# A change to a kernel

A Trainium2 kernel in raw Bass. Each change is traced through the code before it is run; then its result is given, and at the end why.

## The inputs

The reference program's inputs, by name, type and shape:

~~~text
x: float32 [8, 512, 512]
ctx_1024: float32 [8, 512, 512]
g_xattn: float32 [1]
g_ffn: float32 [1]
L0_xattn_Wq: float32 [512, 512]
L0_xattn_bq: float32 [512]
L0_xattn_Wk: float32 [512, 512]
L0_xattn_bk: float32 [512]
L0_xattn_Wv: float32 [512, 512]
L0_xattn_bv: float32 [512]
L0_xattn_Wo: float32 [512, 512]
L0_xattn_bo: float32 [512]
L0_xattn_w1: float32 [64, 3]
L0_xattn_b1: float32 [64]
L0_xattn_w2: float32 [64, 64]
L0_xattn_b2: float32 [64]
L0_xattn_w3: float32 [1, 64]
L0_xattn_b3: float32 [1]
L0_ffn_w1: float32 [2048, 512]
L0_ffn_w2: float32 [512, 2048]
~~~

## The kernel

This version passes the check below. Parts that the changes do not touch are left out, as marked.

~~~python
import math
from contextlib import ExitStack
import concourse.bass as bass
from concourse import mybir
F32 = mybir.dt.float32
F16 = mybir.dt.float16
F8 = mybir.dt.float8e4
ALU = mybir.AluOpType
ACT = mybir.ActivationFunctionType
AX = mybir.AxisListType
P = 128
B, S, D = 8, 512, 512
H, DK = 16, 32
HID = 2048
DH = 64
T = S // P
C = D // P
KC = HID // P
NB = HID // S
G4 = P // DK
EPS = 1e-5
WSCALE = 64.0
QSCALE = 1.0 / math.sqrt(DK)
LOG_T_MIN, LOG_T_MAX = math.log(0.1), math.log(10.0)
SHIFT = 3 * DK
MAGIC = float(3 * 2 ** 22 + 0x6600)
# ... lines 27 to 43 stand in the diff
    def __add__(self, n):
        return Turn(self.step, self.first + n)
# ... lines 46 to 49 left out
class Waits:
# ... lines 51 to 59 left out
        if value.step not in self.fresh:
# ... lines 61 to 66 left out
    def stand(self):
        if self.turn is not None and self.fresh:
            self.eng.sem_inc(self.stood, 1)
# ... lines 70 to 79 stand in the diff
            uses += some(f"turn{t}", 2)
# ... lines 81 to 98 left out
def mm_use(i, stage, k=0):
    if isinstance(i, int) and not 1 <= i <= 6:
        n = STARTS[i] + USES[i][stage, k]
        return n % MM, n // MM
    n = STARTS[1] + USES[1][stage, k]
    return n % MM, (i - 1) * (USES_ALL // MM) + n // MM
def nth(b, per, k):
    return (b + 1) * per + k
class Chain:
    def __init__(self, waits, sem, per, b):
        self.waits, self.sem, self.per, self.base, self.n = waits, sem, per, nth(b, per, 0), 0
# ... lines 110 to 129 left out
def flamingo_kernel(nc, x, ctxT, g_xattn, g_ffn, WqT, bq, WkT, bk, WvT, bv, WoT, bo,
                    w1T, b1, w2T, b2, w3T, b3, f1T, f2T, out):
    with ExitStack() as ctx:
        def sb(name, shape, dt=F32):
            return ctx.enter_context(nc.sbuf_tensor(name, shape, dt))
        def sem(name):
            return ctx.enter_context(nc.semaphore(name))
        qst = [sb(f"qst{p}", [P, H, S], F16) for p in range(2)]
        kst = [sb(f"kst{p}", [P, H, S], F16) for p in range(2)]
        vbuf = [sb(f"vbuf{p}", [P, T, D]) for p in range(2)]
        w_hi = {n: sb(f"w{n}_hi", [P, C, D], F16) for n in "kvqo"}
        w_lo = {n: sb(f"w{n}_lo", [P, C, D], F16) for n in "kvqo"}
        f1 = sb("f1", [P, C, HID], F8)
        f2 = sb("f2", [P, KC, D], F8)
        region1 = sb("region1", [P, 2, T * S])
# ... lines 145 to 149 left out
        region2 = sb("region2", [P, 6, S])
# ... lines 151 to 162 left out
        xT = region4[:, :].bitcast(F16).rearrange("p (l c n) -> p l c n", l=2, c=C)
# ... lines 164 to 167 left out
        c_hi = sb("c_hi", [P, C, S], F16)
        c_lo = sb("c_lo", [P, C, S], F16)
        xres = sb("xres", [P, T, D])
# ... lines 171 to 178 stand in the diff
        ones16 = sb("ones16", [P, P], F16)
# ... lines 180 to 182 left out
        bqk = sb("bqk", [P, 2, C])
# ... lines 184 to 190 left out
        gates = sb("gates", [P, 2])
        tg = sb("tg", [P, 2])
# ... lines 193 to 196 left out
        whalf = sb("whalf", [P, 2, 2])
# ... lines 198 to 201 left out
        zwide = sb("zwide", [P, S // DK])
# ... lines 203 to 208 stand in the diff
        hid1 = sb("hid1", [DH, H])
# ... lines 210 to 228 left out
        mm_ps = b_ps + [o_ps, z_ps]
        mm_16 = [m[:, :].bitcast(F16).rearrange("p (c n) -> p c n", n=P) for m in mm_ps]
        small_in, bqk_in, ident_in = sem("small_in"), sem("bqk_in"), sem("ident_in")
# ... lines 232 to 238 stand in the diff
        qst_in, kst_in, mrow_in = sem("qst_in"), sem("kst_in"), sem("mrow_in")
# ... lines 240 to 246 stand in the diff
        per = {}
# ... lines 248 to 277 left out
        x_lo_done = per_batch("x_lo_done", T)
        c_half = per_batch("c_half", C)
        c_done = per_batch("c_done", C)
        qk_done = per_batch("qk_done", 2 * C)
        qk_lo_done = per_batch("qk_lo_done", 2 * C)
# ... lines 283 to 288 left out
        hq_done = per_batch("hq_done", T)
# ... lines 290 to 296 stand in the diff
            return range(first, first + dense[point])
        def set_tiles(i, s):
# ... lines 299 to 305 stand in the diff
            sp_waits = Waits(sp, stood)
            def at(b):
                return b if isinstance(b, int) else sp_waits.turn * b.step + b.first
            def load_x(b, n):
                if n < 2:
                    sp_waits.wait_ge(c_done, nth(b, C, C - 1 + n))
                else:
                    sp_waits.wait_ge(x_lo_done, nth(b, T, n - 1))
                t = X_ORDER[n]
                sp.dma_start(cin[:, n % 2, :], x[at(b), t * P:(t + 1) * P, :]).then_inc(x_in[n % 2], 16)
            def load_c(b, c):
                if c >= 2:
                    sp_waits.wait_ge(c_done, nth(b, C, c - 1))
                elif not (isinstance(b, int) and b == 1):
                    sp_waits.wait_ge(x_lo_done, nth(b - 1, T, 3 + c))
                else:
                    sp_waits.wait_ge(c_done, nth(0, C, c + 1))
                sp.dma_start(cin[:, c % 2, :], ctxT[at(b), c * P:(c + 1) * P, :]) \
                    .then_inc(c_in[c % 2], 16)
            def load_res(b):
                sp_waits.wait_ge(out_done, (b + 1) * 16 * T)
                sp.dma_start(xres[:, :, :], x[at(b)].rearrange("(t p) d -> p t d", p=P)).then_inc(res_in, 16)
# ... lines 328 to 365 stand in the diff
                    sp_waits.wait_ge(mm_free[bank_n], before + 1)
# ... lines 367 to 374 left out
            def load_w(n, wT):
                sp.dma_start(w_from[n].rearrange("p (c n) -> p c n", c=C),
                             wT.rearrange("(c p) n -> p c n", p=P)).then_inc(w_in[n], 16)
# ... lines 378 to 381 left out
            sp.dma_start(xin[:, :, :], x[0].rearrange("(t p) d -> p t d", p=P)).then_inc(x_first, 16)
# ... lines 383 to 393 stand in the diff
                sp.dma_start(b12[:, 0:1], b1.rearrange("(p o) -> p o", o=1)).then_inc(small_in, 16)
                sp.dma_start(b12[:, 1:2], b2.rearrange("(p o) -> p o", o=1)).then_inc(small_in, 16)
            for f in range(3):
                sp.dma_start(w1r[:, f, :], w1T[f].partition_broadcast(P)).then_inc(small_in, 16)
# ... lines 398 to 406 stand in the diff
        SMALL_LOADS = 10 * 16
        @block.gpsimd
        def _(pool):
            pool_waits = Waits(pool, stood)
# ... lines 411 to 423 left out
                               base=0, pattern=[[-1, P]], channel_multiplier=1).then_inc(ident_in, 1)
# ... lines 425 to 432 stand in the diff
                pool_waits.wait_ge(bias_in, 32)
                pool.tensor_scalar(bias_hi, bias_row, WSCALE, None, ALU.mult).then_inc(bias_step, 1)
# ... lines 435 to 442 left out
            def split_c(b, c):
                pool_waits.wait_ge(c_in[c % 2], b * (16 * C // 2) + 16 * (c // 2 + 1) - 16 * C // 2)
                pool_waits.stand()
# ... lines 446 to 451 stand in the diff
                pool_waits.wait_ge(y_scaled, nth(b, C, G + 1))
                pool_waits.stand()
                pool.tensor_copy(yT[:, 0, G, :], y32).then_inc(y_hi, 1)
                pool_waits.wait_ge(y_hi, nth(b, C, G + 1))
                pool.tensor_tensor(yT[:, 1, G, :], y32, yT[:, 0, G, :], ALU.subtract).then_inc(y_done, 1)
# ... lines 457 to 471 left out
            def split_x(b, n, source):
                half = x_split[X_ORDER[n]]
                pool_waits.wait_ge(x_norm, nth(b, T, n + 1))
                pool_waits.stand()
                pool.tensor_copy(half[:, 0, :], source(n)).then_inc(x_hi_done, 1)
                pool_waits.wait_ge(x_hi_done, nth(b, T, n + 1))
                pool.tensor_tensor(half[:, 1, :], source(n), half[:, 0, :], ALU.subtract).then_inc(x_lo_done, 1)
            def from_cin(n):
# ... lines 480 to 506 stand in the diff
                    pool_waits.wait_ge(mm_free[bank_n], before + 1)
# ... lines 508 to 531 stand in the diff
                    inverse_deviation(i - 1, mv2, mv2_done, var2_eps, rstd2, rstd2_done)
# ... lines 533 to 538 stand in the diff
            act_waits = Waits(act, stood)
            def weight_hi(n, name):
                act_waits.wait_ge(w_in[name], 16)
# ... lines 542 to 557 stand in the diff
                n, t = k // T, k % T
                act_waits.wait_ge(a_max, nth(b, H * T, k + 1))
# ... lines 560 to 577 left out
            def body(i, par):
                has_a, has_b, has_p = stages(i)
                for s in range(SETS):
                    for g in range(G4):
                        if has_b:
                            second_exp(i - 1, s, g)
                        if has_a and g - 1 in set_tiles(i, s):
# ... lines 585 to 592 stand in the diff
                def qk_out(n, stage):
                    kq = 1 if n < C else 0
                    bank_n, before = mm_use(i, stage, n % C)
# ... lines 596 to 603 stand in the diff
                        .then_inc(qk_done, 1)
# ... lines 605 to 608 left out
                for n in range(C):
                    tiles_a(n)
                    if has_p:
# ... lines 612 to 638 stand in the diff
                        qk_out(C + n, "Q")
                    for t in range(1, T, 2) if has_b and n == 1 else ():
                        bank_n, before = mm_use(i, "xq", t)
# ... lines 642 to 647 stand in the diff
                    nc.scalar.activation(hid[:, :], mm_ps[bank_n][0:DH, 0:H], ACT.Gelu,
                                         bias=b12[:, n:n + 1]).then_inc(mm_free[bank_n], 1)
# ... lines 650 to 689 left out
        def _(dve):
# ... lines 691 to 701 left out
            def weight_lo(n, name):
                dve_waits.wait_ge(w_hi_done, n + 1)
                vec.scalar_tensor_tensor(out=w_lo[name][:, :, :].rearrange("p c n -> p (c n)"),
                                         in0=w_from[name], scalar=WSCALE,
                                         in1=w_hi[name][:, :, :].rearrange("p c n -> p (c n)"),
                                         op0=ALU.mult, op1=ALU.subtract).then_inc(w_lo_done, 1)
# ... lines 708 to 859 left out
            def result(i, t):
                bank_n, before = mm_use(i, f"down{t}")
                dve_waits.wait_ge(mm_full[bank_n], before + 1)
# ... lines 863 to 872 stand in the diff
                dve_waits.wait_ge(mm_free[bank_n], before + 1)
                if k == 0:
                    vec.tensor_scalar(s1_127[:, :], wmean[:, 0:1], 1.0 / 127.0, None, ALU.mult)
                else:
# ... lines 877 to 899 stand in the diff
            dve_waits.wait_ge(setup_tanh, 1)
            vec.tensor_scalar(tg_w[:, :], tg[:, 0:1], 1.0 / WSCALE, None, ALU.mult).then_inc(setup_dve, 1)
# ... lines 902 to 924 stand in the diff
                for n in range(C):
# ... lines 926 to 933 stand in the diff
                    tiles_a(C + t)
# ... lines 935 to 938 left out
                if has_b:
                    c.link(residual_stat(i, T - 1))
                    dve_waits.stand()
# ... lines 942 to 952 stand in the diff
                        norm_residual(i - 1, c)
                    if has_b and t == 1:
                        quantise_x(i - 1, c)
                for n in range(C):
                    tiles_a(C + 2 * T + n)
                    if has_b and n == 1:
# ... lines 959 to 964 stand in the diff
# ... lines 965 to 984 left out
        def _(pe):
            pe_waits = Waits(pe, stood)
            mat = nc.tensor.matmul
            def take(i, stage, k=0):
                bank_n, before = mm_use(i, stage, k)
                if not (isinstance(before, int) and before == 0):
                    pe_waits.wait_ge(mm_free[bank_n], before)
                return bank_n
            def drained(i, stage, k=0):
                bank_n, before = mm_use(i, stage, k)
                pe_waits.wait_ge(mm_free[bank_n], before + 1)
            def split_product(bank_n, left, right, tiles=(), bias=None):
                tiles = list(tiles)
# ... lines 998 to 1006 stand in the diff
                    ins = mat(mm_ps[bank_n][:, :], ones16[:, :], bias16[:, bias, :], start=False, stop=True)
                ins.then_inc(mm_full[bank_n], 1)
            def rested(i, has_p, banks):
# ... lines 1010 to 1018 stand in the diff
                slot, t = slot_of(k // T), k % T
                pe_waits.wait_ge(a_exp, nth(b, H * T, k + 1 - A_BANKS))
                mat(a_ps[k % A_BANKS][:, :], qst[par][0:SHIFT, slot, t * P:(t + 1) * P], kst[par][0:SHIFT, slot, :],
                    start=True, stop=True).then_inc(a_full, 1)
# ... lines 1023 to 1040 left out
            def denominators(b, s):
# ... lines 1042 to 1046 left out
                              start=k == 0, stop=k == T - 1)
# ... lines 1048 to 1053 stand in the diff
                if has_b:
                    pe_waits.wait_ge(mrow_in, i * 16)
                    rested(i, has_p, b_ps)
                for s in range(SETS):
# ... lines 1058 to 1072 stand in the diff
                def tiles_a(point):
                    return [lambda k=k: score_a(i, par, k) for k in dense_tiles(i, point)] if has_a else []
# ... lines 1075 to 1081 stand in the diff
                        pe_waits.wait_ge(w_lo_done, 1)
                c_parts = [lambda c, n, x=x: x[:, c, n] for x in (c_hi, c_lo)]
# ... lines 1084 to 1095 left out
                for t in range(T):
                    if has_b:
                        split_product(take(i, "W", t),
                                      [lambda c, l=l: yT[:, l, c, t * P:(t + 1) * P] for l in range(2)],
# ... lines 1100 to 1106 stand in the diff
                        for l in range(2):
                            for c in range(C):
# ... lines 1109 to 1130 stand in the diff
                        split_product(take(i, "Q", n), [lambda c, w=w: w["q"][:, c, cols] for w in (w_hi, w_lo)],
                                      [lambda c, l=l: xT[:, l, c, :] for l in range(2)], tiles_a(C + 2 * T + n))
# ... lines 1133 to 1139 stand in the diff
                            bank_n = take(i, "xq", t)
# ... lines 1141 to 1163 left out
                def down(t):
# ... lines 1165 to 1170 left out
                    ins.then_inc(mm_full[bank_n], 1)
# ... lines 1172 to 1177 stand in the diff
                    if has_b:
# ... lines 1179 to 1182 left out
                            up(t + 2)
# ... lines 1184 to 1190 stand in the diff
                        nc.tensor.transpose(mm_ps[bank_n][0:H * T, 0:P], nmax[:, :, :].rearrange("p h t -> p (h t)"),
# ... lines 1192 to 1239 left out
~~~

## The check

Each version is built for the chip and then run in the instruction-level simulator with its race detector on. The run must end, and the outputs must be finite and agree with the reference within bounds. A version can fail by a data race, a semaphore race, a deadlock, NaN or inf, wrong values, a read of memory that it has not written, or a refusal by the build. The simulator fills memory that was never written with NaN and refuses most reads of bytes that still belong to an earlier tile.

## Change 1, to the kernel above

~~~diff
--- before.py
+++ after.py
@@ -27,17 +27,22 @@
 OFFSET = 1536.0
 SETS = C * T
 A_PLAN = (40, (2, 2, 2, 2, 1, 1, 1, 1, 1, 1, 1, 1, 2, 2, 2, 2))
+A_PLAN_0 = (28, (3, 3, 3, 3, 0, 0, 0, 0, 3, 3, 3, 3, 3, 3, 3, 3))
+A_HEAD = 4
 A_PLAN_7 = (48, (2, 2, 2, 2, 2, 2, 2, 2, 0, 0, 0, 0, 0, 0, 0, 0))
 X_ORDER = (2, 3, 0, 1)
 X_STATS_AT = (8, 13)
 NORM_AT = ((0, 3), (1, 0), (1, 2))
 A_BANKS, E_SLOTS, E_LATE, S_LATE = 4, 3, 1, 2
-assert all(sets + sum(dense) == H * T for sets, dense in (A_PLAN, A_PLAN_7))
+assert all(sets + sum(dense) == H * T for sets, dense in (A_PLAN_0, A_PLAN, A_PLAN_7))
 LINKS_NORM, LINKS_W, LINKS_M, LINKS_F = 3 * C, 6, 11, 5 * T
 LOWEST = -3.0e38
 BIAS_STEPS = 6
-F_STEPS = 6
-SETUP_STEPS = G4 + 7
+SETUP_STEPS = G4 + 6
+MAGNITUDES_AT = {0: 2, 1: 3, 2: 6, 3: 4, 5: 5, 6: 7}
+SCALES_AT = {4: 0, 9: 1}
+TERNARY_AT = {11: 6, 13: 4, 15: 5}
+POOL_CHUNKS, DVE_CHUNKS = (0, 1, 2, 3, 7), (6, 4, 5)
 class Turn:
     def __init__(self, step, first):
         self.step, self.first = step, first
@@ -70,10 +75,13 @@
 def bank_uses(setup, has_p, has_b, has_a):
     def some(stage, count, present=True):
         return [(stage, k) for k in range(count)] if present else []
-    uses = some("S", 1, setup == 0) + some("K", C, has_p) + some("W", T, has_b)
-    uses += some("X", T, has_p) + some("V", T, has_p)
+    uses = some("S", 2, setup == 0) + some("K", C, has_p) + some("W", T, has_b)
+    if setup == 0:
+        uses += some("V", T, has_p) + some("X", T, has_p)
+    else:
+        uses += some("X", T, has_p) + some("V", T, has_p and setup is None)
     uses += some("Q", C, has_p)[:2] + some("xq", T, has_b) + some("Q", C, has_p)[2:]
-    uses += some("S", 1, setup == -1)
+    uses += some("V", T, has_p and setup == -1)
     uses += some("up0", NB, has_b) + some("up1", NB, has_b)
     for t in range(T):
         if has_b:
@@ -171,8 +179,10 @@
         spare = [a[:, :, :].bitcast(F32).rearrange("p (s h) n -> p s (h n)", s=2) for a in (qst[1], kst[1])]
         w_from = {"k": vbuf[1][:, :, :].rearrange("p t n -> p (t n)"),
                   "v": xres[:, :, :].rearrange("p t n -> p (t n)"), "q": spare[0][:, 0, :], "o": spare[0][:, 1, :]}
-        f_from = [spare[1][:, 0, :], spare[1][:, 1, :]] + [w_from[n] for n in "kvqokv"]
-        f_abs_out = region1[:, 0, :]
+        f_again = w_from["v"]
+        f_from = [spare[1][:, 0, :], spare[1][:, 1, :], f_again, region1[:, 1, :], w_from["q"], w_from["o"],
+                  w_from["k"], region2[:, 0:4, :].rearrange("p s n -> p (s n)")]
+        f_abs_out = f2[:, :, :].rearrange("p k n -> p (k n)").bitcast(F32)
         ident16 = sb("ident16", [P, P], F16)
         ident32 = sb("ident32", [P, P])
         ones32 = sb("ones32", [P, P])
@@ -203,6 +213,7 @@
         nmax = sb("nmax", [P, H, T])
         stat = sb("stat", [P, H * T, 6])
         mstep = sb("mstep", [P, 4, H * T])
+        above = [mstep[:, :, :].rearrange("p k n -> p (k n)").bitcast(F16), region2[:, 0, :].bitcast(F16)[:, 0:S]]
         qksum = [sb(f"qksum{p}", [P, 2 * C]) for p in range(2)]
         qkprod = sb("qkprod", [P, C])
         feat = sb("feat", [P, 3, H])
@@ -232,7 +243,7 @@
         w_in = {n: sem(f"w{n}_in") for n in "kvqo"}
         c_in = [sem(f"c_in{n}") for n in range(2)]
         c_first = [sem(f"c_first{n}") for n in range(C)]
-        f_in = [sem(f"f_in{n}") for n in range(8)]
+        f_in = [sem(f"f_in{n}") for n in range(9)]
         kst_ones = sem("kst_ones")
         x_first, res_in = sem("x_first"), sem("res_in")
         x_in = [sem(f"x_in{n}") for n in range(2)]
@@ -240,7 +251,9 @@
         out_done = sem("out_done")
         stood = sem("stood")
         setup_dve, setup_tanh, w_hi_done, w_lo_done = sem("setup_dve"), sem("setup_tanh"), sem("w_hi_done"), sem("w_lo_done")
-        f_abs, f_sum, f_tern = sem("f_abs"), sem("f_sum"), sem("f_tern")
+        f_abs, f_sum, f_below = sem("f_abs"), sem("f_sum"), sem("f_below")
+        tern_step, tern_pool, tern_dve = sem("tern_step"), sem("tern_pool"), sem("tern_dve")
+        bq_scaled = sem("bq_scaled")
         bias_in, bias_step = sem("bias_in"), sem("bias_step")
         mm_full = [sem(f"mm_full{n}") for n in range(MM)]
         mm_free = [sem(f"mm_free{n}") for n in range(MM)]
@@ -290,7 +303,7 @@
         def slot_of(n):
             return (n % G4) * C + n // G4
         def a_plan(i):
-            return A_PLAN_7 if isinstance(i, int) and i == 7 else A_PLAN
+            return {0: A_PLAN_0, 7: A_PLAN_7}[i] if isinstance(i, int) else A_PLAN
         def dense_tiles(i, point):
             sets, dense = a_plan(i)
             first = sets + sum(dense[:point])
@@ -299,7 +312,7 @@
             sets = a_plan(i)[0]
             first = sets * s // SETS
             count = sets * (s + 1) // SETS - first
-            return {g: first + n for n, g in enumerate({2: (0, 2), 3: (0, 1, 2)}[count])}
+            return {g: first + n for n, g in enumerate({1: (1,), 2: (0, 2), 3: (0, 1, 2)}[count])}
         block = ctx.enter_context(nc.Block())
         @block.sync
         def _(sp):
@@ -328,38 +341,64 @@
             def stack(b, par):
                 for stage, dst, s_in, first in ((stage_k, kst[par], kst_in, 0), (stage_q, qst[par], qst_in, C)):
                     if isinstance(b, int) and b == 1 and first == C:
-                        sp_waits.wait_ge(f_tern, 8)
+                        load_f(8)
+                        sp_waits.wait_ge(tern_dve, 3)
+                    if isinstance(b, int) and b == 1 and first == 0:
+                        sp_waits.wait_ge(tern_pool, 2)
+                    if isinstance(b, int) and b <= 1 and first == 0:
+                        sp_waits.wait_ge(bias_step, 1)
+                        sp.dma_start(kst[par][SHIFT:SHIFT + 1, :, :].rearrange("o h n -> o (h n)"),
+                                     ones16[0:H * T, :]).then_inc(kst_ones, 16)
                     sp_waits.wait_ge(qk_lo_done, nth(b, 2 * C, first + C))
                     for slot, part in enumerate((0, 0, 1) if first == 0 else (0, 1, 0)):
                         for g in range(G4):
                             sp.dma_start(dst[slot * DK:(slot + 1) * DK, g * C:(g + 1) * C, :],
                                          stage[g * DK:(g + 1) * DK, part, :, :]).then_inc(s_in, 16)
             def load_f(n):
+                if n == 2:
+                    sp_waits.wait_ge(w_lo_done, 3)
+                elif n == 3:
+                    sp_waits.wait_ge(x_lo_done, nth(0, T, T))
+                elif n == 4:
+                    sp_waits.wait_ge(w_lo_done, 2)
+                elif n == 5:
+                    sp_waits.wait_ge(w_lo_done, 4)
+                elif n == 6:
+                    sp_waits.wait_ge(w_lo_done, 1)
+                elif n == 7:
+                    sp_waits.wait_ge(kst_in, 16 * 3 * G4)
+                elif n == 8:
+                    sp_waits.wait_ge(tern_pool, 3)
+                dst = f_again if n == 8 else f_from[n]
+                n_f2 = min(n, 7) - 4
                 if n < 4:
-                    sp.dma_start(f_from[n], f1T[n * P:(n + 1) * P, :]).then_inc(f_in[n], 16)
+                    sp.dma_start(dst, f1T[n * P:(n + 1) * P, :]).then_inc(f_in[n], 16)
                 else:
-                    sp.dma_start(f_from[n].rearrange("p (k n) -> p k n", k=4),
-                                 f2T.rearrange("(k p) n -> p k n", p=P)[:, 4 * (n - 4):4 * (n - 3), :]) \
+                    sp.dma_start(dst.rearrange("p (k n) -> p k n", k=4),
+                                 f2T.rearrange("(k p) n -> p k n", p=P)[:, 4 * n_f2:4 * (n_f2 + 1), :]) \
                         .then_inc(f_in[n], 16)
             def body(i, par):
                 has_a, has_b, has_p = stages(i)
+                first = isinstance(i, int) and i == -1
                 if isinstance(i, int) and i == 0:
-                    sp_waits.wait_ge(w_lo_done, 4)
-                    load_f(5)
-                    for n in (6, 7):
-                        sp_waits.wait_ge(f_tern, n - 3)
+                    load_f(2)
+                    load_f(3)
+                    load_c(1, 0)
+                    load_c(1, 1)
+                    for n in (4, 5, 7):
                         load_f(n)
-                if has_b:
+                    load_c(1, 2)
+                    load_c(1, 3)
+                elif has_p and not first:
+                    for c in range(C):
+                        load_c(i + 1, c)
+                if has_p and not first:
+                    for n in range(T):
+                        load_x(i + 1, n)
+                if has_b:
+                    sp_waits.wait_ge(tern_pool, 5)
                     load_res(i - 1)
-                if has_p and not (isinstance(i, int) and i == -1):
-                    for c in range(2):
-                        load_c(i + 1, c)
                 if has_p:
-                    for c in range(2, C) if not (isinstance(i, int) and i == -1) else ():
-                        load_c(i + 1, c)
-                    if not (isinstance(i, int) and i == -1):
-                        for n in range(T):
-                            load_x(i + 1, n)
                     stack(i + 1, 1 - par)
                 if has_a:
                     bank_n, before = mm_use(i, "M", 0)
@@ -383,11 +422,11 @@
             with nc.allow_non_contiguous_dma(reason="a few small vectors, once"):
                 sp.dma_start(bqk[:, 0, :], bq.rearrange("(g p) -> p g", p=P)).then_inc(bqk_in, 16)
                 sp.dma_start(bqk[:, 1, :], bk.rearrange("(g p) -> p g", p=P)).then_inc(bqk_in, 16)
-            load_w("v", WvT)
             load_w("q", WqT)
-            load_w("o", WoT)
             sp.dma_start(bias_row[:, 0, :], bv.partition_broadcast(P)).then_inc(bias_in, 16)
             sp.dma_start(bias_row[:, 1, :], bo.partition_broadcast(P)).then_inc(bias_in, 16)
+            load_w("v", WvT)
+            load_w("o", WoT)
             sp.dma_start(gates[:, 0:1], g_xattn.partition_broadcast(P)).then_inc(small_in, 16)
             sp.dma_start(gates[:, 1:2], g_ffn.partition_broadcast(P)).then_inc(small_in, 16)
             with nc.allow_non_contiguous_dma(reason="a few small vectors, once"):
@@ -398,9 +437,7 @@
             sp.dma_start(w2s[:, :], w2T[:, :]).then_inc(small_in, 16)
             sp.dma_start(w3c[:, :], w3T[:, :]).then_inc(small_in, 16)
             sp.dma_start(b3s[:, :], b3.partition_broadcast(P)).then_inc(small_in, 16)
-            for n in range(5):
-                if n >= 2:
-                    sp_waits.wait_ge(w_lo_done, n - 1)
+            for n in (0, 1, 6):
                 load_f(n)
             iterations(sp, sp_waits, body)
             sp_waits.wait_ge(out_done, (B + 1) * 16 * T)
@@ -425,8 +462,6 @@
             pool.affine_select(out=ident32[:, :], in_=ident32[:, :], compare_op=ALU.not_equal, fill=1.0,
                                base=0, pattern=[[-1, P]], channel_multiplier=1).then_inc(ident_in, 1)
             pool_waits.wait_ge(ident_in, 7)
-            pool.memset(kst[0][SHIFT:SHIFT + 1, :, :], 1.0).then_inc(kst_ones, 1)
-            pool_waits.wait_ge(kst_ones, 1)
             pool.memset(ones16[:, :], 1.0).then_inc(bias_step, 1)
             pool.memset(bias16[:, :, :], 0.0).then_inc(bias_step, 1)
             def biases():
@@ -446,6 +481,28 @@
                 pool.tensor_copy(c_hi[:, c, :], cin[:, c % 2, :]).then_inc(c_half, 1)
                 pool_waits.wait_ge(c_half, nth(b, C, c + 1))
                 pool.tensor_tensor(c_lo[:, c, :], cin[:, c % 2, :], c_hi[:, c, :], ALU.subtract).then_inc(c_done, 1)
+            def make_ternary(n):
+                k, again = n // 4, n == 7
+                w = f_again if again else f_from[n]
+                dst = f1[:, n, :] if n < 4 else f2[:, 4 * (n - 4):4 * (n - 3), :].rearrange("p k n -> p (k n)")
+                high = above[1 if again else 0]
+                pool_waits.wait_ge(f_sum, 2 * k + 2)
+                if again:
+                    pool_waits.wait_ge(f_in[8], 16)
+                    pool_waits.wait_ge(kst_in, 2 * 16 * 3 * G4)
+                for m in range(4):
+                    part = slice(m * S, (m + 1) * S)
+                    step = 3 * (4 * POOL_CHUNKS.index(n) + m)
+                    if step > 0:
+                        pool_waits.wait_ge(tern_step, step)
+                    pool.tensor_scalar(high, w[:, part], whalf[:, 1, k:k + 1], None, ALU.is_gt).then_inc(tern_step, 1)
+                    pool_waits.wait_ge(tern_step, step + 1)
+                    pool.tensor_scalar(w[:, part], w[:, part], whalf[:, 0, k:k + 1], None, ALU.is_lt) \
+                        .then_inc(tern_step, 1)
+                    pool_waits.wait_ge(tern_step, step + 2)
+                    pool.tensor_tensor(dst[:, part], high, w[:, part], ALU.subtract, saturate=False).then_inc(tern_step, 1)
+                pool_waits.wait_ge(tern_step, step + 3)
+                pool.sem_inc(tern_pool, 1)
             def split_y(b, G):
                 pool_waits.wait_ge(zrow_done, nth(b, C, G + 1))
                 pool.tensor_tensor(y32, y32, zrow, ALU.mult).then_inc(y_scaled, 1)
@@ -480,27 +537,7 @@
                 return cin[:, n % 2, :]
             def body(i, par):
                 has_a, has_b, has_p = stages(i)
-                if isinstance(i, int) and i == 0:
-                    pool_waits.wait_ge(setup_dve, SETUP_STEPS)
-                    pool_waits.wait_ge(f_tern, 2)
-                    pool_waits.wait_ge(qk_lo_done, nth(0, 2 * C, 2 * C))
-                    pool.memset(kst[1][SHIFT:SHIFT + 1, :, :], 1.0).then_inc(kst_ones, 1)
-                    pool_waits.wait_ge(kst_ones, 2)
-                first = isinstance(i, int) and i == -1
-                if has_p and not first:
-                    for c in range(C):
-                        split_c(i + 1, c)
-                if has_b:
-                    split_y(i - 1, 0)
-                if has_p and not first:
-                    normalise_x(i + 1, 0, from_cin)
-                    for n in range(2):
-                        split_x(i + 1, n, from_cin)
-                if has_b:
-                    split_y(i - 1, 1)
-                    split_y(i - 1, 2)
-                if has_p and not first:
-                    normalise_x(i + 1, 1, from_cin)
+                first, second = (isinstance(i, int) and i == n for n in (-1, 0))
                 def split_qk(n):
                     bank_n, before = mm_use(i, "K" if n < C else "Q", n % C)
                     pool_waits.wait_ge(qk_done, nth(i + 1, 2 * C, n + 1))
@@ -508,24 +545,48 @@
                     stage = stage_k if n < C else stage_q
                     pool.tensor_tensor(stage[:, 1, n % C, :], qk32[:, n % 2, :], stage[:, 0, n % C, :],
                                        ALU.subtract).then_inc(qk_lo_done, 1)
+                if has_p and not first:
+                    for c in range(C):
+                        split_c(i + 1, c)
+                        if second and c % 2 == 1:
+                            make_ternary(c // 2)
+                if has_b:
+                    split_y(i - 1, 0)
+                if has_p and not first and not second:
+                    normalise_x(i + 1, 0, from_cin)
+                    for n in range(2):
+                        split_x(i + 1, n, from_cin)
+                if has_b:
+                    split_y(i - 1, 1)
+                    split_y(i - 1, 2)
+                if has_p and not first and not second:
+                    normalise_x(i + 1, 1, from_cin)
                 if first:
                     inverse_deviation(0, mv1, mv1_done, var1_eps, rstd1, rstd1_done, parts=2, part=1, inc=2)
+                    split_qk(0)
+                    split_qk(1)
                     for n in range(T):
                         half = x_split[X_ORDER[n]]
                         pool_waits.wait_ge(x_norm, nth(0, T, n + 1))
                         pool_waits.wait_ge(x_hi_done, nth(0, T, n + 1))
                         pool.tensor_tensor(half[:, 1, :], xin[:, X_ORDER[n], :], half[:, 0, :], ALU.subtract) \
                             .then_inc(x_lo_done, 1)
+                    biases()
                 for n in range(C):
-                    if has_p:
+                    if has_p and not (first and n < 2):
                         split_qk(n)
+                    if second and n % 2 == 1:
+                        normalise_x(1, n // 2, from_cin)
+                        split_x(1, n - 1, from_cin)
+                        split_x(1, n, from_cin)
                     if has_b and n == 1:
                         split_y(i - 1, C - 1)
-                if first:
-                    biases()
+                if second:
+                    make_ternary(2)
+                    make_ternary(3)
                 if has_b and has_p:
                     pool_waits.wait_ge(y_done, nth(i - 1, C, C))
-                if has_p and not first:
+                if has_p and not first and not second:
                     for n in range(2, T):
                         split_x(i + 1, n, from_cin)
                 if has_b:
@@ -533,6 +594,8 @@
                 if has_p:
                     for n in range(C, 2 * C):
                         split_qk(n)
+                if second:
+                    make_ternary(7)
             iterations(pool, pool_waits, body)
         @block.scalar
         def _(act):
@@ -542,16 +605,11 @@
                 nc.scalar.activation(w_hi[name][:, :, :].rearrange("p c n -> p (c n)"), w_from[name],
                                      ACT.Copy, scale=WSCALE).then_inc(w_hi_done, 1)
             weight_hi(0, "k")
-            weight_hi(1, "v")
-            weight_hi(2, "q")
-            act_waits.wait_ge(small_in, SMALL_LOADS)
-            nc.scalar.activation(tg[:, :], gates[:, :], ACT.Tanh).then_inc(setup_tanh, 1)
+            weight_hi(1, "q")
             def magnitudes(n):
                 act_waits.wait_ge(f_in[n], 16)
                 if n > 0:
-                    act_waits.wait_ge(f_abs, n)
-                if n == 4:
-                    act_waits.wait_ge(qst_in, 16 * 3 * G4)
+                    act_waits.wait_ge(f_abs, (0, 1, 2, 3, 6, 4, 5, 7).index(n))
                 nc.scalar.activation(f_abs_out, f_from[n], ACT.Abs,
                                      accum_out=wabs[:, n // 4, n % 4:n % 4 + 1]).then_inc(f_abs, 1)
             def first_exp(b, k):
@@ -585,8 +643,8 @@
                             late_exp(i, set_tiles(i, s)[g - 1])
                     if has_a and G4 - 1 in set_tiles(i, s):
                         late_exp(i, set_tiles(i, s)[G4 - 1])
-                    if isinstance(i, int) and i == 0 and s < 4:
-                        magnitudes(4 + s)
+                    if isinstance(i, int) and i == 0 and s in MAGNITUDES_AT:
+                        magnitudes(MAGNITUDES_AT[s])
                 def tiles_a(point):
                     for k in dense_tiles(i, point) if has_a else ():
                         late_exp(i, k)
@@ -596,8 +654,6 @@
                     act_waits.wait_ge(mm_full[bank_n], before + 1)
                     if n >= 2:
                         act_waits.wait_ge(qk_lo_done, nth(i + 1, 2 * C, n - 1))
-                    if n == C and isinstance(i, int) and i <= 0:
-                        act_waits.wait_ge(f_abs, 4 * (i + 2))
                     bias, scale = bqk[:, kq, n % C:n % C + 1], (1.0 if kq else QSCALE) / WSCALE
                     nc.scalar.activation(qk32[:, n % 2, :], mm_ps[bank_n][:, :], ACT.Identity, bias=bias, scale=scale,
                                          accum_out=qksum[1 - par][:, kq * C + n % C:kq * C + n % C + 1]) \
@@ -612,27 +668,34 @@
                         qk_out(n, "K")
                 for t in range(T):
                     tiles_a(C + t)
-                for n in range(T) if has_p else ():
-                    bank_n, before = mm_use(i, "X", n)
-                    t = X_ORDER[n]
-                    act_waits.wait_ge(mm_full[bank_n], before + 1)
-                    nc.scalar.activation(xT[:, :, :, t * P:(t + 1) * P].rearrange("p l c n -> p (l c) n"),
-                                         mm_16[bank_n], ACT.Copy).then_inc(mm_free[bank_n], 1)
-                if isinstance(i, int) and i == 0:
-                    act_waits.wait_ge(f_tern, 7)
-                for t in range(T):
-                    tiles_a(C + T + t)
-                    if has_p:
-                        bank_n, before = mm_use(i, "V", t)
+                def x_out():
+                    for n in range(T):
+                        bank_n, before = mm_use(i, "X", n)
+                        t = X_ORDER[n]
                         act_waits.wait_ge(mm_full[bank_n], before + 1)
-                        nc.scalar.activation(vbuf[1 - par][:, t, :], mm_ps[bank_n][:, :], ACT.Copy,
-                                             scale=1.0 / WSCALE).then_inc(mm_free[bank_n], 1)
-                if isinstance(i, int) and i == -1:
+                        nc.scalar.activation(xT[:, :, :, t * P:(t + 1) * P].rearrange("p l c n -> p (l c) n"),
+                                             mm_16[bank_n], ACT.Copy).then_inc(mm_free[bank_n], 1)
+                def v_out():
+                    for t in range(T):
+                        tiles_a(C + T + t)
+                        if has_p:
+                            bank_n, before = mm_use(i, "V", t)
+                            act_waits.wait_ge(mm_full[bank_n], before + 1)
+                            nc.scalar.activation(vbuf[1 - par][:, t, :], mm_ps[bank_n][:, :], ACT.Copy,
+                                                 scale=1.0 / WSCALE).then_inc(mm_free[bank_n], 1)
+                first, second = (isinstance(i, int) and i == n for n in (-1, 0))
+                if has_p and not second:
+                    x_out()
+                if first:
+                    weight_hi(2, "v")
                     weight_hi(3, "o")
-                    for n in range(4):
-                        magnitudes(n)
-                if isinstance(i, int) and i == -1:
-                    act_waits.wait_ge(setup_dve, SETUP_STEPS)
+                    act_waits.wait_ge(bq_scaled, 1)
+                else:
+                    if second:
+                        act_waits.wait_ge(tern_dve, 1)
+                    v_out()
+                if second:
+                    x_out()
                 for n in range(C):
                     tiles_a(C + 2 * T + n)
                     if has_p:
@@ -642,6 +705,12 @@
                         act_waits.wait_ge(mm_full[bank_n], before + 1)
                         nc.scalar.activation(xqT[:, :, t * P:(t + 1) * P], mm_16[bank_n][:, 0:C, :], ACT.Copy,
                                              bias=-OFFSET).then_inc(mm_free[bank_n], 1)
+                if first:
+                    magnitudes(0)
+                    magnitudes(1)
+                    v_out()
+                    act_waits.wait_ge(small_in, SMALL_LOADS)
+                    nc.scalar.activation(tg[:, :], gates[:, :], ACT.Tanh).then_inc(setup_tanh, 1)
                 def mlp(n, hid):
                     bank_n, before = mm_use(i, "M", n + 1)
                     act_waits.wait_ge(mm_full[bank_n], before + 1)
@@ -863,10 +932,10 @@
                 vec.scalar_tensor_tensor(out=xres[:, t, :], in0=mm_ps[bank_n][:, :], scalar=out_scale[:, t:t + 1],
                                          in1=xres[:, t, :], op0=ALU.mult, op1=ALU.add) \
                     .then_inc(mm_free[bank_n], 1)
-            def ternary_scale(i, k):
+            def ternary_scale(k):
                 dve_waits.wait_ge(f_abs, 4 * (k + 1))
                 vec.tensor_reduce(wsum[:, k:k + 1], wabs[:, k, :], AX.X, ALU.add).then_inc(f_sum, 1)
-                bank_n, before = mm_use(i, "S", 0)
+                bank_n, before = mm_use(0, "S", k)
                 dve_waits.wait_ge(mm_full[bank_n], before + 1)
                 vec.tensor_scalar(wmean[:, k:k + 1], mm_ps[bank_n][:, 0:1], 1.0 / (HID * D), EPS,
                                   ALU.mult, ALU.max).then_inc(mm_free[bank_n], 1)
@@ -877,23 +946,24 @@
                     vec.tensor_scalar(s2_127[:, :], wmean[:, 1:2], tg[:, 1:2], None, ALU.mult)
                 vec.tensor_scalar(whalf[:, 0, k:k + 1], wmean[:, k:k + 1], -0.5, None, ALU.mult)
                 vec.tensor_scalar(whalf[:, 1, k:k + 1], wmean[:, k:k + 1], 0.5, None, ALU.mult).then_inc(f_sum, 1)
-                dve_waits.wait_ge(f_sum, F_STEPS * k + 2)
             def make_ternary(n):
-                w, k = f_from[n], n // 4
-                dst = f1[:, n, :] if n < 4 else f2[:, 4 * (n - 4):4 * (n - 3), :].rearrange("p k n -> p (k n)")
-                vec.tensor_scalar(dst, w, whalf[:, 0, k:k + 1], None, ALU.is_lt, saturate=False) \
-                    .then_inc(f_sum, 1)
-                dve_waits.wait_ge(f_sum, F_STEPS * k + 3 + n % 4)
-                vec.scalar_tensor_tensor(out=dst, in0=w, scalar=whalf[:, 1, k:k + 1], in1=dst,
-                                         op0=ALU.is_gt, op1=ALU.subtract, saturate=False).then_inc(f_tern, 1)
+                order = DVE_CHUNKS.index(n)
+                w = f_from[n]
+                dst = f2[:, 4 * (n - 4):4 * (n - 3), :].rearrange("p k n -> p (k n)")
+                dve_waits.wait_ge(f_sum, 4)
+                vec.tensor_scalar(dst, w, whalf[:, 0, 1:2], None, ALU.is_lt, saturate=False).then_inc(f_below, 1)
+                dve_waits.wait_ge(f_below, order + 1)
+                vec.scalar_tensor_tensor(out=dst, in0=w, scalar=whalf[:, 1, 1:2], in1=dst,
+                                         op0=ALU.is_gt, op1=ALU.subtract, saturate=False).then_inc(tern_dve, 1)
             weight_lo(0, "k")
             stat_first_x()
-            weight_lo(1, "v")
+            weight_lo(1, "q")
             norm_first_x()
-            weight_lo(2, "q")
             dve_waits.wait_ge(bqk_in, 32)
+            vec.tensor_scalar(bqk[:, 0, :], bqk[:, 0, :], QSCALE, None, ALU.mult).then_inc(bq_scaled, 1)
+            weight_lo(2, "v")
+            weight_lo(3, "o")
             dve_waits.wait_ge(small_in, SMALL_LOADS)
-            vec.tensor_scalar(bqk[:, 0, :], bqk[:, 0, :], QSCALE, None, ALU.mult).then_inc(setup_dve, 1)
             for f, factor in enumerate((1.0 / (S * S), -1.0 / S, 1.0 / (S * (S - 1.0) * (S / 2) ** 2))):
                 vec.tensor_scalar(w1r[:, f, :], w1r[:, f, :], factor, None, ALU.mult).then_inc(setup_dve, 1)
             vec.tensor_scalar(w3s[:, :], ones32[0:DH, :], w3c[:, 0:1], None, ALU.mult).then_inc(setup_dve, 1)
@@ -902,23 +972,22 @@
             vec.tensor_scalar(tg[:, 1:2], tg[:, 1:2], 1.0 / 127.0, None, ALU.mult).then_inc(setup_dve, 1)
             def body(i, par):
                 has_a, has_b, has_p = stages(i)
+                second = isinstance(i, int) and i == 0
                 for s in range(SETS):
                     for g in range(G4):
                         if has_a and g in set_tiles(i, s):
                             tile_a(i, set_tiles(i, s)[g])
                         if has_b and (s % T, g) in NORM_AT and s >= T:
                             normalise(i - 1, s // T - 1, NORM_AT.index((s % T, g)))
-                    if has_p and not (isinstance(i, int) and i == -1) and s in X_STATS_AT:
+                    if has_p and has_b and s in X_STATS_AT:
                         stat_x(i + 1, X_STATS_AT.index(s))
-                    if isinstance(i, int) and i == 0:
-                        if s == 6:
-                            ternary_scale(0, 1)
-                        if s in (9, 12):
-                            make_ternary(s // 3 + 1)
+                    if second and s in SCALES_AT:
+                        ternary_scale(SCALES_AT[s])
+                    if second and s in TERNARY_AT:
+                        make_ternary(TERNARY_AT[s])
                 def tiles_a(point):
                     for k in dense_tiles(i, point) if has_a else ():
                         tile_a(i, k)
-                first = isinstance(i, int) and i == -1
                 if has_b:
                     normalise(i - 1, C - 1, 0)
                     normalise(i - 1, C - 1, 1)
@@ -926,8 +995,8 @@
                     tiles_a(n)
                     if has_b and n == 0:
                         normalise(i - 1, C - 1, 2)
-                    if isinstance(i, int) and i == 0 and n in (1, 3):
-                        make_ternary(6 + n // 2)
+                    if second and n % 2 == 0:
+                        stat_x(1, n // 2)
                 if has_b:
                     c = Chain(dve_waits, w_link, LINKS_W, i - 1)
                 for t in range(T):
@@ -942,11 +1011,6 @@
                     for t in range(T):
                         ins = vec.bn_aggr(mv2[:, t, :], st6[:, t, :])
                     ins.then_inc(mv2_done, 1)
-                if first:
-                    weight_lo(3, "o")
-                    ternary_scale(-1, 0)
-                    for n in range(4):
-                        make_ternary(n)
                 for t in range(T):
                     tiles_a(C + T + t)
                     if has_b and t == 0:
@@ -959,6 +1023,8 @@
                         turned_xq(i)
                 for late in range(H * T - S_LATE, H * T) if has_a else ():
                     row_stat(i, late)
+                if second:
+                    dve_waits.wait_ge(tern_pool, 4)
                 if has_a:
                     features(i, par)
                 if has_b:
@@ -998,9 +1064,10 @@
                 if tiles:
                     tiles.pop(0)()
                 pairs = [(c, l, r) for c in range(C) for l, r in ((0, 0), (0, 1), (1, 0))]
-                for c, l, r in pairs:
-                    if tiles and (c, l, r) == pairs[len(pairs) // 2]:
-                        tiles.pop(0)()
+                places = {len(pairs) * (n + 1) // (len(tiles) + 1): tile for n, tile in enumerate(tiles)}
+                for n, (c, l, r) in enumerate(pairs):
+                    if n in places:
+                        places[n]()
                     ins = mat(mm_ps[bank_n][:, :], left[l](c), right[r](c),
                               start=(c, l, r) == pairs[0], stop=bias is None and (c, l, r) == pairs[-1])
                 if bias is not None:
@@ -1010,9 +1077,9 @@
                 for k in range(MM):
                     if mm_ps[mm_use(i, "K" if has_p else "W", k)[0]] in banks:
                         take(i, "K" if has_p else "W", k)
-            def magnitude_sum(i, k):
-                pe_waits.wait_ge(f_sum, F_STEPS * k + 1)
-                bank_n = take(i, "S", 0)
+            def magnitude_sum(k):
+                pe_waits.wait_ge(f_sum, 2 * k + 1)
+                bank_n = take(0, "S", k)
                 mat(mm_ps[bank_n][:, 0:1], ones32[:, :], wsum[:, k:k + 1], start=True, stop=True) \
                     .then_inc(mm_full[bank_n], 1)
             def score_a(b, par, k):
@@ -1048,6 +1115,7 @@
                 ins.then_inc(set_used, 1)
             def body(i, par):
                 has_a, has_b, has_p = stages(i)
+                first, second = (isinstance(i, int) and i == n for n in (-1, 0))
                 if has_a:
                     pe_waits.wait_ge(qst_in, (i + 1) * (16 * 3 * G4))
                     pe_waits.wait_ge(kst_in, (i + 1) * (16 * 3 * G4))
@@ -1058,15 +1126,15 @@
                     for g in range(G4):
                         if has_b:
                             score_b(i - 1, 1 - par, s, g)
-                        if has_a and g in set_tiles(i, s):
+                        if has_a and g in set_tiles(i, s) and not (second and set_tiles(i, s)[g] < A_HEAD):
                             score_a(i, par, set_tiles(i, s)[g])
                         if has_b:
                             if s > 0 and g == 1:
                                 values(i, has_p, i - 1, 1 - par, s - 1)
                             if s > 0 and g == 3:
                                 denominators(i - 1, s - 1)
-                    if isinstance(i, int) and i == 0 and s == 6:
-                        magnitude_sum(0, 1)
+                    if second and s in SCALES_AT:
+                        magnitude_sum(SCALES_AT[s])
                 if has_b:
                     values(i, has_p, i - 1, 1 - par, SETS - 1)
                     denominators(i - 1, SETS - 1)
@@ -1075,7 +1143,6 @@
                 def alone(tiles):
                     for tile in tiles:
                         tile()
-                first = isinstance(i, int) and i == -1
                 if has_p:
                     pe_waits.wait_ge(c_done, nth(i + 1, C, C))
                     if first:
@@ -1100,7 +1167,7 @@
                                       [lambda c, w=w: w["o"][:, c, :] for w in (w_hi, w_lo)], tiles_a(C + t), bias=1)
                     else:
                         alone(tiles_a(C + t))
-                if has_p:
+                def turned_x():
                     for n, t in enumerate(X_ORDER):
                         pe_waits.wait_ge(x_lo_done, nth(i + 1, T, n + 1))
                         bank_n = take(i, "X", n)
@@ -1109,22 +1176,34 @@
                                 ins = nc.tensor.transpose(mm_16[bank_n][:, l * C + c, :],
                                                           x_split[t][:, l, c * P:(c + 1) * P], ident16[:, :])
                         ins.then_inc(mm_full[bank_n], 1)
+                def v_products():
+                    for t in range(T):
+                        rows = slice(t * P, (t + 1) * P)
+                        if first and t >= 2:
+                            if t == 2:
+                                pe_waits.wait_ge(qst_in, 16 * 3 * G4)
+                                pe_waits.wait_ge(kst_in, 16 * 3 * G4)
+                            score_a(0, 0, 2 * t - 4)
+                            score_a(0, 0, 2 * t - 3)
+                        if has_p:
+                            split_product(take(i, "V", t), [lambda c, x=x: x(c, rows) for x in c_parts],
+                                          [lambda c, w=w: w["v"][:, c, :] for w in (w_hi, w_lo)], tiles_a(C + T + t),
+                                          bias=0)
+                        else:
+                            alone(tiles_a(C + T + t))
+                if has_p and not second:
+                    turned_x()
                 if first:
                     pe_waits.wait_ge(w_lo_done, 2)
-                    pe_waits.wait_ge(bias_step, BIAS_STEPS)
-                for t in range(T):
-                    rows = slice(t * P, (t + 1) * P)
-                    if has_p:
-                        split_product(take(i, "V", t), [lambda c, x=x: x(c, rows) for x in c_parts],
-                                      [lambda c, w=w: w["v"][:, c, :] for w in (w_hi, w_lo)], tiles_a(C + T + t), bias=0)
-                    else:
-                        alone(tiles_a(C + T + t))
+                else:
+                    v_products()
+                if second:
+                    turned_x()
                 if has_p:
                     for t in range(T):
                         drained(i, "X", t)
-                        drained(i, "V", t)
-                    if first:
-                        pe_waits.wait_ge(w_lo_done, 3)
+                        if not first:
+                            drained(i, "V", t)
                 for n in range(C):
                     cols = slice(n * P, (n + 1) * P)
                     if has_p:
@@ -1133,7 +1212,9 @@
                     else:
                         alone(tiles_a(C + 2 * T + n))
                     if first and n == C - 1:
-                        magnitude_sum(-1, 0)
+                        pe_waits.wait_ge(w_lo_done, 3)
+                        pe_waits.wait_ge(bias_step, BIAS_STEPS)
+                        v_products()
                     if has_b and n == 1:
                         for t in range(T):
                             pe_waits.wait_ge(xq_done, nth(i - 1, T, t + 1))
@@ -1172,6 +1253,8 @@
                 if has_b:
                     for t in range(T):
                         drained(i, "xq", t)
+                    pe_waits.wait_ge(tern_pool, 5)
+                    pe_waits.wait_ge(tern_dve, 3)
                     up(0)
                     up(1)
                 for t in range(T):
@@ -1184,7 +1267,7 @@
                     if has_a and t == 0:
                         if isinstance(i, int) and i == 0:
                             pe_waits.wait_ge(setup_dve, SETUP_STEPS)
-                            pe_waits.wait_ge(kst_ones, 2)
+                            pe_waits.wait_ge(kst_ones, 32)
                         pe_waits.wait_ge(feat_done, nth(i, 1, 1))
                         bank_n = take(i, "M", 0)
                         pe_waits.stand()
~~~

### Trace

1. The hunks, in the diff's order.
- Constants: A_PLAN_0, A_HEAD, the ternary schedule; SETUP_STEPS loses one.
- bank_uses: two "S" uses at 0; V after Q at -1; V before X at 0.
- f_from, f_again, f_abs_out: chunk sources move; the Abs output goes to f2.
- `above` lies over mstep and region2; nine f_in; new semaphores f_below, tern_step, tern_pool, tern_dve, bq_scaled.
- a_plan, set_tiles: iteration 0 gets its own plan.
- SP: kst row 96 filled by DMA; load_f gates; order of load_c, load_x, load_res; weight load order.
- Pool: the memsets of kst go; make_ternary arrives; the opening waits of iteration 0 go; splits reorder.
- ACT: weight, magnitude, X and V order; waits on f_abs and setup_dve go.
- DVE: scales at s=4 and 9, chunks 6, 4, 5; bq_scaled; stat_x placement.
- PE: split_product places, head scores, V moved after Q in iteration -1, new waits before `up`.

2. Tile plans. 28 + 12 + 0 + 12 + 12 = 64, so the assert holds. `28*s//16` gives counts of 1 or 2, both keys present. With three tiles one is popped and two remain, at 12*1//3 = 4 and 12*2//3 = 8; with one remaining, 6, as before. Tiles 0 to 3 are scored in iteration -1 and skipped later by `< A_HEAD`, so k stays in order on PE.

3. Banks. Iteration -1 on PE runs K, X, Q, V, and ACT runs K, x_out, Q, v_out: the list agrees. Iteration 0 runs S at s=4 and s=9, K, V, X, Q; ACT does v_out and then x_out. Two S uses replace one in each setup iteration, so the total before iteration 1 is unchanged. The caller of bank_uses is left out.

4. Magnitudes. ACT takes chunks 0, 1 and then 2, 3, 6, 4, 5, 7; the index tuple asks f_abs for 0, 1, 2, 3, 4, 5, 6, 7 in that order. f_abs_out is 16*512 bytes = 2048 fp32, the right width. Could chunk 6 of f2 be made ternary while Abs still writes f2? DVE waits f_sum 4, which follows f_abs 8. Closed.

5. f_sum. The reduction gives 1 and whalf gives 2; for k=1, 3 and 4. PE waits 1 and 3, Pool `2*k+2` = 2 and 4. These agree.

6. Chunk sources. w_lo_done now counts k, q, v, o. load_f(4) waits 2 (q), load_f(2) waits 3 (v), load_f(5) waits 4 (o), load_f(6) waits 1 (k). Each source has been read by then. Chunk 2 in xres is overwritten by load_f(8) only after tern_pool 3; load_res waits tern_pool 5. vbuf[1] is written after `act_waits.wait_ge(tern_dve, 1)`, and chunk 6 is the first DVE chunk. kst[1] waits tern_pool 2, qst[1] tern_dve 3. All closed.

7. Pool's make_ternary. Steps run 0, 3, ..., 57, each instruction waiting for the previous one; `pool.sem_inc(tern_pool, 1)` follows `wait_ge(tern_step, step + 3)`, so it is a true completion mark. mstep holds 4*64 fp32 = 512 F16 = S. DVE waits tern_pool 4 before features. Chunk 7's use of region2 precedes Pool's next split_c, hence PE's next K product and ACT's next stage_k write.

8. Deadlock in iteration 0. Could stat_x(1, 1) at n=2 block K? It needs load_x(1, 2) and (1, 3), which need split_x(1, 0) and (1, 1), which follow split_qk(1), which needs K products 0 and 1; DVE has by then done the tiles of points 0 and 1. No cycle. make_ternary(0) sits between split_c(1, 1) and split_c(1, 2) and needs f_sum 2, which needs ACT at s=1 and DVE at s=4 only.

9. The kst row: source ones16[0:64, :] is 64*128 = 8192 elements, destination 16*512 = 8192, in a flattened shape. Whether the builder takes unequal shapes is not shown; the counts match. PE waits kst_ones 32 for both DMAs.

10. The removed Pool block. In the old iteration 0 it waited `qk_lo_done, nth(0, 2 * C, 2 * C)`, among others, before `split_c(1, ...)`. What does split_c write, and who still reads it? It writes `c_hi[:, c, :]` and `c_lo[:, c, :]`. Their readers on PE are the K products and the V products, through `c_parts`.

11. How did the old order protect V of batch 0? PE ran V, then `drained(i, "V", t)` for all t, then Q. Pool's Q splits depended on ACT's Q, on PE's Q, hence on drained V. So Pool's own split_qk(4..7) already ordered it after V, and the first split_c after that was safe. In iterations 0 to 6 V still precedes Q with `drained` between, so that argument survives there.

12. In iteration -1 the new PE order is Q for n = 0..3, then, inside `if first and n == C - 1`, waits w_lo_done 3 and bias_step 6, then v_products(). The drain is dropped: `if not first: drained(i, "V", t)`. Pool's split_qk(4..7) now depend on Q alone, which precedes V.

13. Does anything else hold Pool's split_c(1, 0)? Its lines are `wait_ge(c_in[0], ...)`, `stand()`, then the tensor_copy into c_hi. stand() acts only when `self.turn is not None`, so with the integer iterations outside a turn it gives no order. c_in[0] follows load_c(1, 0), which waits c_done nth(0, C, 1), the count of the batch 0 split. Ahead of it on SP stand stack(0), waiting for qk_lo_done, and load_f(2) and load_f(3), waiting w_lo_done 3 and x_lo_done. None waits for mm_full, mm_free or V of batch 0.

14. Could V be finished anyway? V for t = 2 begins with `wait_ge(qst_in, 192)` and `wait_ge(kst_in, 192)`, met only after all of stack(0)'s DMAs land. Those are issued by SP just before load_f(2), load_f(3) and load_c(1, 0). So V at t = 2 and 3 reads all four c slices of c_hi and c_lo in the very window in which Pool copies batch 1 into c_hi[:, 0, :]. The Trainium skill's overview says engines run in parallel and synchronise only through semaphores, so unsynchronised access to one memory is a hazard. The write after read has no edge.

15. Forecast: steps 2 to 8 close and step 9 leaves a small build doubt. The unordered access to c_hi and c_lo between PE's V products of iteration -1 and Pool's split_c(1, ...) stands on every schedule as a missing order, so the race detector should report a data race first, before any wrong value is compared.

Verdict before the run: it fails with a data race (chance of passing: 8 in 100).

### Result

The version failed with a data race.

~~~text
RaceCondition: Single-core race (core 0)
WRITE(c_hi) without proper synchronization with prior op READ(c_hi) which is PE instruction #130, but this WRITE is only synchronized with PE instructions through #128.
Prior Instruction I-6195 :  PE Matmult out=[dt.float32@o_ps_set:[[512, 128], [1, 512]]] in=[dt.float16@wv_lo_set:[[2048, 128], [1, 512]], dt.float16@c_hi_set:[[2048, 128], [1, 128]]] start_tensor_calc=False stop_tensor_calc=False tile_size=(128, 128) tile_position=(0, 0) 
Current Instruction I-526 :  PL TensorCopy wait:S[c_in0]>=16 out=[dt.float16@c_hi_set:[[2048, 128], [1, 512]]] in=[dt.float32@cin_set:[[1024, 128], [1, 512]]]  update:S[c_half]++1
~~~

## Trying a fix

Steps 12 to 14 found this fault. PE #130, I-6195, is a V product of iteration -1 reading c_hi with wv_lo into o_ps; Pool's I-526 is split_c(1, 0), gated by c_in0 at 16. Its known PE order ends at #128.

~~~diff
--- before.py
+++ after.py
@@ -547,4 +547,7 @@
                                        ALU.subtract).then_inc(qk_lo_done, 1)
                 if has_p and not first:
+                    for t in range(T) if second else ():
+                        bank_n, before = mm_use(-1, "V", t)
+                        pool_waits.wait_ge(mm_free[bank_n], before + 1)
                     for c in range(C):
                         split_c(i + 1, c)
~~~

Each V bank's mm_free count follows its mm_full, so all four waits put every V read before the first write of c_hi or c_lo. V needs only iteration -1's splits and biases, the first stack and weights, so no cycle appears. Later mm_free increments follow the counted ones through take. The main risk is a hidden second fault in the regions the change reuses, whose left-out lines cannot be counted. Chance of passing: 77 in 100.

The patched version passed the check.

The run confirms that the four waits cure the race on c_hi; c_lo is covered too (not run on a chip). They order slightly more than needed: `mm_free` also waits for ACT's copies, where `mm_full` of the last V product would do. Lost is any overlap of batch 1's splits with V. The forecast's "V needs only" is false: `v_out` follows `magnitudes(0)` and `magnitudes(1)`, which wait on f_in.

## Why change 1 failed

The rule comes from the code, the message and the Trainium skill's overview: engines are ordered only by semaphores, so an overwrite needs a chain of waits from the last read. Before the change that chain ran from V through the drain and Q to Pool's `split_qk`. A chip could be harmed too: the overview calls unsynchronised access a real hazard, and the copy could replace operands in use (not run).

The trace in hindsight. The forecast was right. Steps 12 to 14 decided it. Two details are false, and neither touches the verdict. Step 8 says that f_sum 2 needs ACT and DVE only, but DVE's second f_sum increment also follows a wait on `mm_full` for PE's `magnitude_sum(0)` at s=4. Step 14 says that qst_in and kst_in at 192 cover all of stack(0)'s DMAs, but the DMA of the kst row counts on `kst_ones`. Step 14 names V at t = 2 and 3; PE's count, 48 for K, 32 for X and 48 for Q, makes 128, so the reported read is likely at t = 0 if no left-out line adds a PE instruction. The same missing order covers it. Step 7 on `stage_k` in region2, and step 13 on the batch 0 split, rested on left-out lines. The patched version differs only by the added waits, so its pass settles, for the simulator, the doubts of steps 3 to 9: banks, counts, deadlock and the kst row shapes. The trace named no second fault, and the run showed none.

To carry over. When a consumer is moved behind another stage on its engine, or its drain is dropped, check which buffer overwrites had been ordered only through the old sequence: here c_hi and c_lo, after V moved behind Q.
